# A change to a kernel

A Trainium2 kernel in raw Bass. Each change is traced through the code before it is run; then its result is given, and at the end why.

## The inputs

From the reference program:

~~~python
kernel_name = 'mk_perceiver_d1_seqx_r8_75bda9'
~~~

The reference program's inputs, by name, type and shape:

~~~text
x: float32 [16, 64, 128]
ctx_1024: float32 [16, 1601, 128]
L0_xattn_ln1_g: float32 [128]
L0_xattn_ln1_b: float32 [128]
L0_xattn_ln2_g: float32 [128]
L0_xattn_ln2_b: float32 [128]
L0_xattn_Wq: float32 [128, 1024]
L0_xattn_Wkv: float32 [128, 2048]
L0_xattn_Wo: float32 [1024, 128]
L0_attn_Wq: float32 [256, 128]
L0_attn_Wk: float32 [256, 128]
L0_attn_Wv: float32 [256, 128]
L0_attn_Wo: float32 [128, 256]
L0_attn_lq1: float32 [16, 8]
L0_attn_lk1: float32 [16, 8]
L0_attn_lq2: float32 [16, 8]
L0_attn_lk2: float32 [16, 8]
L0_attn_rms_scale: float32 [16]
L0_ffn_gate_w: float32 [8, 128]
L0_ffn_gate_b: float32 [8]
L0_ffn_expert_w: float32 [8, 128, 128]
L0_ffn_expert_b: float32 [8, 128]
~~~

## The kernel

This version passes the check below. Parts that the changes do not touch are left out, as marked.

~~~python
import concourse.bass as bass
from concourse import mybir
from contextlib import ExitStack
F32 = mybir.dt.float32
F16 = mybir.dt.float16
BF16 = mybir.dt.bfloat16
ALU = mybir.AluOpType
ACT = mybir.ActivationFunctionType
AX = mybir.AxisListType
B, NQ, D = 16, 64, 128
NCTX = 1601
H, DH = 16, 64
# ... lines 13 to 28 left out
TB = 8
SH, SD = 16, 8
NE = 8
class Turn:
    def __init__(self, off):
        self.off = off
    def plus(self, d):
        return Turn(self.off + d)
    def times(self, per, add=0):
        return per * self.off + add
class Signal:
    def __init__(self, sem, per=1, start=0):
        self.sem, self.per, self.start = sem, per, start
# ... lines 42 to 51 left out
def some(first, count):
    return [("m", n) for n in range(first, first + count)]
# ... lines 54 to 111 left out
def perceiver(nc, x, ctx_in, ln1_g, ln1_b, ln2_g, ln2_b, Wq, Wkv, Wo, aWq, aWk, aWv, aWo,
              lq1, lk1, lq2, lk2, rms_scale, gate_w, gate_b, expert_w, expert_b, out):
    es = ExitStack()
    with es:
        def sb(name, shape, dt=F32):
            return es.enter_context(nc.sbuf_tensor(name, shape, dt))
        def sem(name, per=1, start=0):
            return Signal(es.enter_context(nc.semaphore(name)), per, start)
        ident = sb("ident", [128, 128])
        ident16 = sb("ident16", [128, 128], F16)
# ... lines 122 to 127 left out
        def part(start, size, dt=F32):
            v = region[:, start:start + size]
            return v if dt == F32 else v.bitcast(dt)
        wqT = part(0, 1024).rearrange("p (n d) -> p n d", d=128)
        wkT = part(1024, 2048).rearrange("p (n d) -> p n d", d=256)
        wo_sb = part(3072, 1024).rearrange("p (n d) -> p n d", d=128)
        G = part(4096, 4096).rearrange("p (h c) -> p h c", h=H)
        wvT = part(8192, 2048).rearrange("p (n d) -> p n d", d=256)
        wo32 = [part(at, 512).rearrange("p (h c) -> p h c", h=2) for at in (2048, 2560, 7168, 7680)]
        q_hi = [part(2048 * p, 1024, F16) for p in range(2)]
        q_lo = [part(2048 * p + 1024, 1024, F16) for p in range(2)]
        p_hi = [part(4096 + 1024 * k, 512, F16) for k in range(NPB)]
        p_lo = [part(4608 + 1024 * k, 512, F16) for k in range(NPB)]
        o_sb = part(8192, 2048).rearrange("p (k n) -> p k n", k=2)
        E = [part(2048 * p, 2048).rearrange("p (g c k n) -> p g c k n", g=4, c=2, k=2) for p in range(2)]
        ET = [part(4096 + 2048 * p, 2048).rearrange("p (r h n) -> p r h n", r=4, h=4) for p in range(2)]
        prod = [part(8192 + 1024 * p, 1024).rearrange("p (e o) -> p e o", o=D) for p in range(2)]
# ... lines 145 to 147 left out
        G_hi = sb("G_hi", [128, H, 256], F16)
# ... lines 149 to 205 left out
        gw_sb = sb("gw_sb", [NE, 128])
        gwT = sb("gwT", [128, NE])
        gbias = sb("gbias", [128, NE])
        ew = sb("ew", [128, NE, 128])
        o_hi = sb("o_hi", [128, 2, COLS], F16)
        o_lo = ew[:].rearrange("p e o -> p (e o)").bitcast(F16).rearrange("p (c n) -> p c n", c=2)
        eb = sb("eb", [NE, 128])
        inv_dram = nc.dram_tensor("inv_dram", (2, COLS), F32, kind="Internal").ap()
        S = es.enter_context(nc.psum_tensor("S", [128, 4, 512], F32))
        OA = es.enter_context(nc.psum_tensor("OA", [128, 2, 512], F32))
        WW = es.enter_context(nc.psum_tensor("WW", [128, 2, 512], F32))
        W = [WW[:, k, :] for k in range(2)]
# ... lines 218 to 318 left out
        fold_banks = [W[0][:, 0:256], W[1][:, 0:256], OA[:, 0, 0:256], OA[:, 1, 0:256]]
# ... lines 320 to 323 left out
        def wo_slice(t, g):
            first, _ = wo_heads(g)
# ... lines 326 to 330 left out
        AMAX_OUT = [(S[0:1, 3, 0:128], S[:, 3, 256:257]), (OA[0:1, 0, 0:256], OA[:, 1, 0:2])]
        def largest_turned(pe, k):
            pe.wait_ge(amax_rdy.sem, k + 1)
            row, _ = AMAX_OUT[k]
# ... lines 335 to 339 left out
        def largest_spread(pe, k):
            _, column = AMAX_OUT[k]
# ... lines 342 to 344 left out
        def largest_of_rows(dve, k):
            dve.wait_ge(amax_row.sem, k + 1)
            row, _ = AMAX_OUT[k]
# ... lines 348 to 414 left out
        def left_copied(eng, copy, turn):
# ... lines 416 to 418 left out
            copy(left_pT[:], W[BANK[("left_turned", 0)]][0:16, 0:128]).then_inc(free["left_turned"].sem, 1)
        def latent_outputs(eng, copy, turn):
# ... lines 421 to 423 left out
            for k in range(2):
                copy(o_sb[:, 1, k * HALF:(k + 1) * HALF], W[BANK[("ol", k)]]).then_inc(free["ol"].sem, 1)
# ... lines 426 to 430 left out
                vec.tensor_tensor(o_sb[:, 1, cols], o_sb[:, 1, cols], rb[:, cols], ALU.mult)\
                  .then_inc(o_normed.sem, 1)
        def outputs_low(eng, vec, turn):
            for k in range(2):
                cols = slice(k * HALF, (k + 1) * HALF)
                eng.wait_ge(o_hi_done.sem, o_hi_done.upto(turn, k))
                for j in ((slice(0, 1), slice(1, 2)) if turn is LAST else (slice(0, 2),)):
                    ins = vec.tensor_tensor(o_lo[:, j, cols], o_sb[:, j, cols], o_hi[:, j, cols], ALU.subtract)
                ins.then_inc(o_split.sem, 1)
        Qs = [sb(f"Qs{p}", [128, 2, 128]) for p in range(2)]
        Kx = [sb(f"Kx{p}", [128, 2, 4, 128]) for p in range(2)]
        VW = SD * 2 + 1
        Vb = [sb(f"Vb{p}", [128, 2, SH, 2, VW]) for p in range(2)]
        amx = sb("amx", [128, 32])
        arc = sb("arc", [128, 2, 16])
        t12 = sb("t12", [128, 2, 16, 16])
        Ob = sb("Ob", [128, 256])
        Osq = sb("Osq", [128, 256])
        Oc = sb("Oc", [128, 256])
        oms = sb("oms", [128, 3, SH])
        OcT = sb("OcT", [128, 2, 128])
        lg = sb("lg", [128, 10, TB, NE])
        g1 = sb("g1", [128, 4, TB])
        rank = sb("rank", [128, NE])
        ln = sb("ln", [128, TB + 1, 4])
        ln_st = sb("ln_st", [128, 6])
        gT = part(7168, 1024)[0:NE, :]
        xb = attnT[:].rearrange("p (t d) -> p t d", d=D)
        ta = {n: sem("ta_" + n, {"et": 4, "et_out": 4, "scores": 2, "shifted": 2, "exp": 2, "max": 2}.get(n, 1)) for n in (
            "x1t", "h", "ht", "hcopy",
            "projqk", "projv", "q", "kx", "vb", "scores", "max", "shifted", "exp", "et", "et_out", "pv",
            "r", "r2", "t12", "ob", "sq", "ms", "ms2", "ms3", "oc",
            "side0", "side0_out", "side1", "side1_out", "var", "rstd", "h2",
            "gexp_in", "gexp", "gates", "gates_t", "gt")}
        ex_mm, ex_bias, ex_xb, ex_scaled, ex_summed, ex_even, ex_odd, ex_out = (
            sem("ex_" + n) for n in ("mm", "bias", "xb", "scaled", "summed", "even", "odd", "out"))
        tail_pool = sem("tail_pool")
        wt_t, wt_c = sem("wt_t"), sem("wt_c")
        lam_in, lam_exp = sem("lam_in"), sem("lam_exp")
        vb_clear = sem("vb_clear")
        ex_read = sem("ex_read")
        LAST = Turn(B - 1)
        LAST_OUT = {("pj", k): OA[:, 1, :] for k in range(2)}
        EARLY = TB - 1
# ... lines 475 to 480 stand in the diff
            return Turn(n - 1)
        def early_bank(k):
            return W[k][:, 0:128 * (4 if k == 0 else EARLY - 4)]
        def early_x1(pe):
            for k in range(2):
                for t in range(4 * k, min(4 * k + 4, EARLY)):
                    ins = nc.tensor.transpose(W[k][:, 128 * (t % 4):128 * (t % 4) + 128],
                                              attnT[:, 128 * t:128 * t + 128], ident[:])
            ins.then_inc(ta["x1t"].sem, 1)
        def early_sums(dve, k):
            if k == 0:
                wait(dve, "x1t", Turn(0))
                dve.wait_ge(ld_res.sem, 16)
                dve.wait_ge(split.sem, split.upto(LAST, GROUPS - 1))
            tiles = xres[:, 4 * k:min(4 * k + 4, EARLY), :].rearrange("p t d -> p (t d)")
            return nc.vector.tensor_tensor(tiles, early_bank(k), tiles, ALU.add)
        def early_variances(dve, link, u):
            if u == X1_AT:
                early_sums(dve, 0)
                early_sums(dve, 1).then_inc(x1_read.sem, 1)
                dve.wait_ge(x1_read.sem, 1)
                for t in range(0, 3):
                    nc.vector.bn_stats(st[:, t, :], xres[:, t, :])
            if u == X1_AT + 1:
                for t in range(3, EARLY):
                    ins = nc.vector.bn_stats(st[:, t, :], xres[:, t, :])
                link(ins)
                stats_combine(128, EARLY, link).then_inc(var_rdy.sem, 1)
        def early_columns(pe):
            wait(pe, "h", Turn(0))
            for k in range(2):
                for t in range(4 * k, min(4 * k + 4, EARLY)):
                    ins = nc.tensor.transpose(W[k][:, 128 * (t % 4):128 * (t % 4) + 128], hn[:, t, :], ident[:])
            ins.then_inc(ta["ht"].sem, 1)
        def early_columns_out(act):
            wait(act, "ht", Turn(0))
            act.wait_ge(pv_done.sem, pv_done.upto(LAST.plus(-1), TILES - 1))
            for k in range(2):
                w = 128 * (4 if k == 0 else EARLY - 4)
                ins = nc.scalar.copy(hT[:, 512 * k:512 * k + w], early_bank(k))
            ins.then_inc(ta["hcopy"].sem, 1)
        def inverse_deviation(pool, n):
            pool.wait_ge(var_rdy.sem, n + 1)
            w = TB if n == 0 else EARLY
# ... lines 525 to 563 left out
        def ones_of_values(pool, count):
            for p in range(2):
                ins = nc.gpsimd.memset(Vb[p][:].rearrange("p j h a d -> p (j h a d)"), 0.0)
            for e in range(NE):
                ins = nc.gpsimd.memset(rank[:, e:e + 1], float(NE - e))
            ins.then_inc(pool_link.sem, 1)
            count += 1
            for a in range(2):
                pool.wait_ge(pool_link.sem, count)
# ... lines 573 to 575 left out
                count += 1
            pool.wait_ge(pool_link.sem, count)
            nc.gpsimd.memset(mhalf[:, 0:1], -0.5).then_inc(vb_clear.sem, 1)
            pool.wait_ge(vb_clear.sem, 1)
        SMALL_OUT = [OA[:, 0, :], OA[:, 1, :], W[1][:, 0:NE]]
        def small_weights_tensor(pe, g):
# ... lines 582 to 594 left out
            if g == 2:
                pe.wait_ge(free["q"].sem, free["q"].upto(Turn(0), 3))
                ins = nc.tensor.transpose(w, gw_sb[:], ident[0:NE, 0:NE])
# ... lines 598 to 614 left out
        def wait(eng, name, turn):
            eng.wait_ge(ta[name].sem, ta[name].upto(turn))
# ... lines 617 to 622 left out
        def side_out(item, turn):
            if turn is LAST and item in LAST_OUT:
                return LAST_OUT[item]
            return W[BANK[item]]
# ... lines 627 to 638 left out
        def tail_vector(dve, link):
# ... lines 640 to 649 left out
            def combine(t):
# ... lines 651 to 658 left out
                nc.vector.tensor_tensor(t12[:], pv[:, :, :, 0:2 * SD], bc(arc[:], 2 * SD), ALU.mult)\
                  .then_inc(ta["t12"].sem, 1)
                wait(dve, "t12", t)
                if not first(t):
                    wait(dve, "oc", t.plus(-1))
                v = t12[:].rearrange("p c (n a) d -> p (c n) a d", a=2)
# ... lines 665 to 681 left out
            def side_reads(n):
                wait(dve, "side1", side(n))
                if n <= TB:
                    x_ = xres[:, n - 1, :]
                    ins = nc.vector.tensor_tensor(x_, OA[:, 1, 0:128], x_, ALU.add)
                if n == X1_SIDE:
                    x_ = xres[:, EARLY, :]
                    ins = nc.vector.tensor_tensor(x_, OA[:, 1, 256:384], x_, ALU.add)
                for k, t in enumerate(h2_tiles(n)):
                    ins = nc.vector.tensor_tensor(lg[:, 0, t, :], OA[:, 1, 128 + NE * k:128 + NE * k + NE], gbias[:],
                                                  ALU.add)
                ins.then_inc(ta["side1_out"].sem, 1)
                wait(dve, "side1_out", side(n))
                if n <= TB:
                    ln_statistics(link, n - 1)
                if n == X1_SIDE:
                    ln_statistics(link, TB)
            def gating(g):
# ... lines 700 to 702 left out
                rk = rank[:].unsqueeze(1).to_broadcast([128, n, NE])
                def largest(src, dst, tmp, mxi, m2i):
                    link(nc.vector.tensor_reduce(G1(mxi), src, AX.X, ALU.max))
                    link(nc.vector.tensor_tensor(tmp, src, bc(G1(mxi), NE), ALU.is_equal))
                    link(nc.vector.tensor_tensor(tmp, tmp, rk, ALU.mult))
                    link(nc.vector.tensor_reduce(G1(m2i), tmp, AX.X, ALU.max))
                    link(nc.vector.tensor_tensor(dst, tmp, bc(G1(m2i), NE), ALU.is_equal))
                def first_choice():
                    largest(L(0), L(1), L(2), 0, 1)
                    nc.vector.tensor_tensor(L(8), L(0), bc(G1(0), NE), ALU.subtract).then_inc(ta["gexp_in"].sem, 1)
                    link(nc.vector.scalar_tensor_tensor(L(3), L(1), -3e38, L(0), ALU.mult, ALU.add))
                def second_choice():
# ... lines 715 to 720 left out
                    nc.vector.tensor_tensor(L(7), L(6), bc(G1(2), NE), ALU.mult).then_inc(ta["gates"].sem, 1)
                    wait(dve, "gates", Turn(g))
                return first_choice, second_choice
            def weigh_experts(t, first, stop):
                if first == 0:
                    dve.wait_ge(ex_mm.sem, t + 1)
                for e in range(first, stop):
                    acc = xres[:, t, :] if e == 0 else xb[:, t, :]
                    ins = nc.vector.scalar_tensor_tensor(xb[:, t, :], expert_banks(t)[e // 4][:, D * (e % 4):D * (e % 4) + D],
                                                         lg[:, 7, t, e:e + 1], acc, ALU.mult, ALU.add)
                    if e < NE - 1:
                        link(ins)
                    else:
                        ins.then_inc(ex_read.sem, 1)
                        dve.wait_ge(ex_read.sem, t // 2 + 1)
            def close_experts(t):
                dve.wait_ge(ex_bias.sem, t + 1)
                nc.vector.tensor_tensor(xb[:, t, :], W[t % 2][:, 0:128], xb[:, t, :], ALU.add).then_inc(ex_odd.sem, 1)
            def add_bias(t):
                dve.wait_ge(ex_bias.sem, t + 1)
                nc.vector.tensor_tensor(xb[:, t, :], W[t % 2][:, 0:128], xres[:, t, :], ALU.add).then_inc(ex_xb.sem, 1)
            maxima(Turn(0), 0)
            maxima(Turn(0), 1)
            for m in range(TB):
                t = Turn(m)
                if m > 0:
                    combine(t.plus(-1))
                if m > 1:
                    side_reads(m - 1)
                if m + 1 < TB:
                    maxima(t.plus(1), 0)
                if m + 2 < TB:
                    keys(dve, t.plus(2), W[0][:, 256:512])
                if m == TB - 1:
                    first0, second0 = gating(0)
                    first0()
                if m > 0:
                    group_norm(t.plus(-1))
                if m > 1:
                    ln_normalise(dve, m - 2).then_inc(ta["h2"].sem, 1)
                if m - 1 == X1_SIDE:
                    ln_normalise(dve, TB).then_inc(ta["h"].sem, 1)
                if m + 1 < TB:
                    maxima(t.plus(1), 1)
                if m == 0:
                    reciprocals(dve, LAST)
            first1, second1 = gating(1)
            combine(Turn(TB - 1))
            side_reads(TB - 1)
            second0()
            group_norm(Turn(TB - 1))
            ln_normalise(dve, TB - 2).then_inc(ta["h2"].sem, 1)
            weigh_experts(1, 0, 4)
            side_reads(TB)
            weigh_experts(1, 4, 6)
            ln_normalise(dve, TB - 1).then_inc(ta["h2"].sem, 1)
            weigh_experts(1, 6, NE)
            add_bias(0)
            close_experts(1)
            side_reads(SIDES)
            first1()
            second1()
            add_bias(2)
            weigh_experts(3, 0, NE)
            close_experts(3)
            weigh_experts(5, 0, NE)
            add_bias(4)
            close_experts(5)
            weigh_experts(7, 0, 4)
            add_bias(6)
            weigh_experts(7, 4, NE)
            close_experts(7)
        def tail_gpsimd(pool):
            def inverse_rms(t):
                wait(pool, "ms2", t)
                nc.gpsimd.tensor_tensor(oms[:, 2, :], oms[:, 1, :], mhalf[:], ALU.pow).then_inc(ta["ms3"].sem, 1)
            denominators(pool, nc.gpsimd, LAST)
            inverse_rms(Turn(0))
            normalise_outputs(pool, nc.gpsimd, LAST)
            outputs_low(pool, nc.gpsimd, LAST)
            for n in range(1, TB):
                inverse_rms(Turn(n))
                ln_deviation(pool, n - 1)
                if n == X1_SIDE:
                    ln_deviation(pool, TB)
            ln_deviation(pool, TB - 1)
            n = 0
            for t in range(0, TB, 2):
                pool.wait_ge(ex_scaled.sem, t // 2 + 1)
                pr = prod[t // 2 % 2]
                for m in (4, 2, 1):
                    n += 1
                    nc.gpsimd.tensor_tensor(pr[:, 0:m, :], pr[:, 0:m, :], pr[:, m:2 * m, :], ALU.add)\
                      .then_inc(tail_pool.sem, 1)
                    pool.wait_ge(tail_pool.sem, n)
                pool.wait_ge(ex_xb.sem, t // 2 + 1)
                nc.gpsimd.tensor_tensor(xb[:, t, :], xb[:, t, :], pr[:, 0, :], ALU.add).then_inc(ex_even.sem, 1)
        def queries(act, t, src):
            wait(act, "projqk", t)
            nc.scalar.copy(Qs[t.off % 2][:].rearrange("p c n -> p (c n)"), src).then_inc(ta["q"].sem, 1)
        def values(act, t, src):
            wait(act, "projv", t)
            if first(t):
                act.wait_ge(vb_clear.sem, 1)
            if t.off >= 2:
                wait(act, "pv", t.plus(-2))
            v = src.rearrange("p (j h d) -> p j h d", j=2, h=SH)
            for a in range(2):
                r = slice(64 * a, 64 * a + 64)
                ins = nc.scalar.copy(Vb[t.off % 2][r, :, :, a, 0:2 * SD], v[r])
            ins.then_inc(ta["vb"].sem, 1)
        def tail_scalar(act, outputs, outputs_high, projected):
            def exp(t, k):
                act.wait_ge(ta["shifted"].sem, ta["shifted"].upto(t, k))
                e = E[t.off % 2][:, 2 * k:2 * k + 2].rearrange("p g c k n -> p (g c k n)")
                nc.scalar.activation(e, e, ACT.Exp, scale=SD ** -0.5).then_inc(ta["exp"].sem, 1)
            def weights(t, r):
                act.wait_ge(ta["et"].sem, ta["et"].upto(t, r))
                if t.off >= 2 and r == 0:
                    wait(act, "pv", t.plus(-2))
                nc.scalar.copy(ET[t.off % 2][:, r].rearrange("p h n -> p (h n)"), OA[:, r % 2, :])\
                  .then_inc(ta["et_out"].sem, 1)
            def side_copies(n):
                wait(act, "side0", side(n))
                if n <= TB:
                    ins = nc.scalar.copy(OcT[:].rearrange("p c n -> p (c n)"), OA[:, 0, 0:256])
                if n == H_SIDE:
                    ins = nc.scalar.copy(hT[:, 128 * EARLY:128 * TB], OA[:, 0, 384:512])
                if h2_tiles(n):
                    t, w = h2_tiles(n)[0], 128 * len(h2_tiles(n))
                    ins = nc.scalar.copy(hT[:, 128 * t:128 * t + w], OA[:, 0, 256:256 + w])
                ins.then_inc(ta["side0_out"].sem, 1)
            def gate_exponentials(g):
                wait(act, "gexp_in", Turn(g))
                lo, n = GATES[g][0], len(GATES[g])
                nc.scalar.activation(lg[:, 9, lo:lo + n, :], lg[:, 8, lo:lo + n, :], ACT.Exp).then_inc(ta["gexp"].sem, 1)
            def gate_columns(g):
                wait(act, "gates_t", Turn(g))
                for bank, at, t, n in gate_places(g):
                    ins = nc.scalar.copy(gT[:, 128 * t:128 * (t + n)], W[bank][0:NE, at:at + 128 * n])
                ins.then_inc(ta["gt"].sem, 1)
            def scale_experts(t):
                act.wait_ge(ex_mm.sem, t + 1)
                if t >= 4:
                    act.wait_ge(ex_even.sem, t // 2 - 1)
                for e in range(NE):
# ... lines 867 to 874 left out
            for m in range(TB):
# ... lines 876 to 885 left out
                if m + 2 < TB:
                    queries(act, t.plus(2), W[0][:, 0:256])
                if 0 < m < TB - 1:
                    values(act, t.plus(1), W[1])
# ... lines 890 to 899 left out
            wait(act, "gates", Turn(0))
# ... lines 901 to 903 left out
            side_copies(SIDES)
# ... lines 905 to 907 left out
            wait(act, "gates", Turn(1))
            gate_columns(1)
            scale_experts(6)
        def project(t, dst):
            for k in range(2):
                for c in range(2):
                    o = 256 * k + 128 * c
                    ins = nc.tensor.matmul(dst[:, o:o + 128], wqkT[:, k, c, :], tile_cols(hT, t), start=True, stop=True)
            ins.then_inc(ta["projqk"].sem, 1)
        def project_values(t, dst):
            for j in range(2):
                cols = hT[:, 128 * t.off + 64 * j:128 * t.off + 64 * j + 64]
                for a in range(2):
                    ins = nc.tensor.matmul(dst[64 * a:64 * a + 64, 256 * j:256 * j + 256], cols, wvaT[:],
                                           start=True, stop=True)
            ins.then_inc(ta["projv"].sem, 1)
        def expert_banks(t):
            if t == 5:
                return [OA[:, k, :] for k in range(2)]
# ... lines 927 to 929 left out
        def tail_tensor(pe, side_item, weigh):
            mm = nc.tensor.matmul
            def self_scores(t, k):
# ... lines 933 to 938 left out
                for g in (2 * k, 2 * k + 1):
                    mm(S[:, g, :], identb[:], mask[:].unsqueeze(1).to_broadcast([128, 8, NQ]),
                       start=True, stop=False)
                for c in range(2):
                    for j in range(2):
                        for g in (2 * k, 2 * k + 1):
                            r = slice(32 * g, 32 * g + 32)
                            ins = mm(S[64 * j:64 * j + 64, g, 256 * c:256 * c + 256],
# ... lines 947 to 949 left out
            def transpose_exponentials(t, r):
# ... lines 951 to 954 left out
                for h in range(4):
                    ins = nc.tensor.transpose(OA[:, r % 2, 128 * h:128 * h + 128], E[t.off % 2][:, r, h // 2, h % 2, :],
                                              ident[:])
                ins.then_inc(ta["et"].sem, 1)
            def weigh_values(t):
                wait(pe, "vb", t)
                if more(t):
                    wait(pe, "vb", t.plus(1))
                if t.off + 2 < TB:
                    wait(pe, "kx", t.plus(2))
                for r in range(4):
                    pe.wait_ge(ta["et_out"].sem, ta["et_out"].upto(t, r))
                    for h in range(4):
                        c, n = h // 2, 2 * r + h % 2
                        for j in range(2):
                            ins = mm(W[c][64 * j:64 * j + 64, 2 * VW * n:2 * VW * n + 2 * VW],
                                     ET[t.off % 2][:, r, h, 64 * j:64 * j + 64],
                                     Vb[t.off % 2][:, j, 8 * c + n].rearrange("p a d -> p (a d)"),
                                     start=True, stop=True)
                ins.then_inc(ta["pv"].sem, 1)
            def side_transposes(n):
                if n <= TB:
                    wait(pe, "oc", Turn(n - 1))
                    for c in range(2):
                        ins = nc.tensor.transpose(OA[:, 0, 128 * c:128 * c + 128], Oc[:, 128 * c:128 * c + 128], ident[:])
                for k, t in enumerate(h2_tiles(n)):
                    wait(pe, "h2", Turn(t))
                    ins = nc.tensor.transpose(OA[:, 0, 256 + 128 * k:384 + 128 * k], hn[:, t, :], ident[:])
                if n == H_SIDE:
                    wait(pe, "h", Turn(1))
                    ins = nc.tensor.transpose(OA[:, 0, 384:512], hn[:, EARLY, :], ident[:])
                ins.then_inc(ta["side0"].sem, 1)
            def side_products(n):
                wait(pe, "side0_out", side(n))
                if n == PJ_SIDE:
                    pe.wait_ge(free["pj"].sem, free["pj"].upto(LAST))
                if n > TB - 1:
                    wait(pe, "side1_out", side(n - 1))
                if n <= TB:
                    for c in range(2):
                        ins = mm(OA[:, 1, 0:128], OcT[:, c, :], woaT[:, c, :], start=(c == 0), stop=(c == 1))
                if n == X1_SIDE:
                    ins = nc.tensor.transpose(OA[:, 1, 256:384], attnT[:, 128 * EARLY:128 * TB], ident[:])
                for k, t in enumerate(h2_tiles(n)):
                    ins = mm(OA[:, 1, 128 + NE * k:128 + NE * k + NE], hT[:, 128 * t:128 * t + 128], gwT[:],
                             start=True, stop=True)
                ins.then_inc(ta["side1"].sem, 1)
            def experts(t):
                if t == 0:
                    pe.wait_ge(ld_ew.sem, 16)
                if t < 2:
                    pe.wait_ge(ta["shifted"].sem, ta["shifted"].upto(Turn(TB - 1), t))
                elif t == 5:
                    wait(pe, "side1_out", side(SIDES))
                elif t % 2 == 0:
                    pe.wait_ge(ex_scaled.sem, t // 2)
                else:
                    pe.wait_ge(ex_read.sem, 1 if t == 3 else 2)
                for c in range(2):
                    ins = mm(expert_banks(t)[c], hT[:, 128 * t:128 * t + 128],
                             ew[:, 4 * c:4 * c + 4, :].rearrange("p e o -> p (e o)"), start=True, stop=True)
                ins.then_inc(ex_mm.sem, 1)
            def expert_bias(t):
                if t >= 2:
                    done = ex_odd if t % 2 else ex_xb
                    pe.wait_ge(done.sem, t // 2)
                mm(W[t % 2][:, 0:128], gT[:, 128 * t:128 * t + 128], eb[:], start=True, stop=True)\
                    .then_inc(ex_bias.sem, 1)
            def gate_transposes(g):
                wait(pe, "gates", Turn(g))
                if g == 0:
                    wait(pe, "t12", Turn(TB - 1))
                if g == 1:
                    pe.wait_ge(ex_xb.sem, 2)
                for bank, at, t, n in gate_places(g):
                    for k in range(n):
# ... lines 1031 to 1036 stand in the diff
            self_scores(Turn(0), 1)
            weigh(LAST, LAT - 1)
            wait(pe, "vb", Turn(1))
            weigh(LAST, LAT)
            for m in range(TB):
                t = Turn(m)
                if m > 1:
                    side_transposes(m - 1)
                if m - 1 == PJ_SIDE:
                    side_item(("pj", 0), LAST)
                    side_item(("pj", 1), LAST)
                if m + 1 < TB:
                    self_scores(t.plus(1), 0)
                if m > 1:
                    side_products(m - 1)
                if m == 0:
                    pe.wait_ge(oa_free.sem, oa_free.upto(LAST))
                    pe.wait_ge(free["ol"].sem, free["ol"].upto(LAST, 1))
                else:
                    wait(pe, "t12", t.plus(-1))
                if m + 2 < TB:
                    project(t.plus(2), W[0])
                if 0 < m < TB - 1:
                    project_values(t.plus(1), W[1])
                transpose_exponentials(t, 0)
                if m > 1:
                    wait(pe, "side1_out", side(m - 1))
                transpose_exponentials(t, 1)
                if m + 1 < TB:
                    self_scores(t.plus(1), 1)
                transpose_exponentials(t, 2)
                transpose_exponentials(t, 3)
                weigh_values(t)
            side_transposes(TB - 1)
# ... lines 1071 to 1079 stand in the diff
            expert_bias(1)
            side_transposes(SIDES)
            side_products(SIDES)
            experts(3)
            expert_bias(2)
            expert_bias(3)
            experts(4)
            experts(5)
            gate_transposes(1)
            experts(6)
            wait(pe, "gt", Turn(1))
            expert_bias(4)
            expert_bias(5)
            experts(7)
            expert_bias(6)
            expert_bias(7)
        block = es.enter_context(nc.Block())
        @block.sync
        def _(sp):
            with nc.allow_non_contiguous_dma(reason="columns of gains and biases"):
                for k, v in enumerate((ln1_g, ln1_b, ln2_g, ln2_b)):
                    sp.dma_start(grow[0:1, k, :], v.rearrange("(o n) -> o n", o=1)).then_inc(ld_gb.sem, 16)
            sp.dma_start(lx[:], x.rearrange("(t j) q d -> (j q) t d", j=2)).then_inc(ld_x.sem, 16)
            load_raw(sp, Turn(0))
            sp.dma_start(wo_sb[:], Wo.rearrange("(n p) d -> p n d", p=128)).then_inc(ld_wo.sem, 16)
            sp.dma_start(wkv_sb[:, H * DH:2 * H * DH], Wkv[:, H * DH:2 * H * DH]).then_inc(ld_wv.sem, 16)
            load_raw(sp, Turn(1))
            for k, wt in enumerate((aWq, aWk)):
                sp.dma_start(wqk_sb[:, k], wt.rearrange("(c p) d -> p c d", p=128)).then_inc(ld_a.sem, 16)
            sp.dma_start(wv_sb[:], aWv.rearrange("(c p) d -> p c d", p=128)).then_inc(ld_a.sem, 16)
            sp.dma_start(woa_sb[:], aWo).then_inc(ld_a.sem, 16)
            for k, v in enumerate((lq1, lk1, lq2, lk2)):
                sp.dma_start(lv[:, k, :], v.rearrange("h (o d) -> o (h d)", o=1).to_broadcast([128, 128]))\
                  .then_inc(ld_a.sem, 16)
            with nc.allow_non_contiguous_dma(reason="one scale per row"):
                for h in range(8):
                    sp.dma_start(rmsc[16 * h:16 * h + 16, :], rms_scale.rearrange("(p o) -> p o", o=1))\
                      .then_inc(ld_a.sem, 16)
            sp.dma_start(gw_sb[:], gate_w).then_inc(ld_a.sem, 16)
            sp.dma_start(gbias[:], gate_b.rearrange("(o e) -> o e", o=1).to_broadcast([128, NE])).then_inc(ld_a.sem, 16)
            sp.dma_start(eb[:], expert_b).then_inc(ld_a.sem, 16)
            transposes(sp, Turn(0))
            left_columns(sp, Turn(0))
            load_raw(sp, Turn(2))
            sp.wait_ge(lk_done.sem, 1)
            for k in range(2):
                sp.dma_start(lk_even[k][NQ:128], lk[k][0:NQ]).then_inc(ld_lk.sem, 16)
            for b in range(B):
                if b + 1 < B:
                    transposes(sp, Turn(b + 1))
# ... lines 1130 to 1146 left out
        def _(dve):
# ... lines 1148 to 1191 left out
            link(nc.vector.tensor_copy(gb[:], OA[:, 0, 0:4]))
# ... lines 1193 to 1254 left out
            for k in range(2):
                dve.wait_ge(g_hi_rdy.sem, k + 1)
                nc.vector.scalar_tensor_tensor(chunk(G_lo, k), chunk(G, k), sigma[:, 1:2], chunk(G_hi, k),
                                               ALU.mult, ALU.subtract).then_inc(g_rdy.sem, 1)
            amax_values(0)
            def wo_scale():
                dve.wait_ge(amax_all.sem, 2)
                _, column = AMAX_OUT[1]
# ... lines 1263 to 1274 left out
            def queries_low(turn, c):
# ... lines 1276 to 1278 left out
                nc.vector.tensor_tensor(q_lo[p][:, cols], W[BANK[("q", c)]], q_hi[p][:, cols], ALU.subtract)\
                  .then_inc(free["q"].sem, 1)
            def maxima(turn, n):
# ... lines 1282 to 1286 left out
                nc.vector.tensor_reduce(mx[:, r, c:c + 1], W[BANK[("m", n)]][:, 0:width], AX.X, ALU.max)\
# ... lines 1288 to 1297 left out
            def left_scores(turn):
                dve.wait_ge(pe_item["left_scores"].sem, pe_item["left_scores"].upto(turn))
                parts = W[BANK[("left_scores", 0)]][:, 0:32].rearrange("p (r c) -> p r c", c=4)[:, :, 0:3]
# ... lines 1301 to 1305 left out
            def slot(b, prep=True, post=True, stats=True):
                nxt = b.plus(1)
                tile = 0
                for u in range(UNITS):
# ... lines 1310 to 1343 left out
                    if b is LAST and u == TILE0_AT:
                        keys(dve, Turn(0), W[0][:, 256:512])
                    if b is LAST and u == KEYS1_AT:
                        keys(dve, Turn(1), W[0][:, 256:512])
# ... lines 1348 to 1376 left out
        def _(pool):
# ... lines 1378 to 1389 left out
            nc.gpsimd.tensor_copy(ident16[:], ident[:]).then_inc(consts.sem, 1)
# ... lines 1391 to 1467 left out
            for k in range(2, 4):
                pool.wait_ge(g_hi_rdy.sem, k + 1)
                nc.gpsimd.tensor_tensor(chunk(G_lo, k), chunk(G, k), chunk(G_hi, k), ALU.subtract)\
# ... lines 1471 to 1510 left out
        def _(act):
            act.dma_start(wq_sb, Wq).then_inc(ld_wq.sem, 16)
            act.dma_start(wkv_sb[:, 0:H * DH], Wkv[:, 0:H * DH]).then_inc(ld_wk.sem, 16)
            def evict(n):
                act.wait_ge(pe_w.sem, n + 1)
                if n < FOLDS:
                    hp, kind = n // 2, n % 2
                    dst = (wqT[:, hp, :], wkT[:, hp, :])[kind]
                    ins = nc.scalar.copy(dst, fold_bank(n)[:, 128:256] if kind == 0 else fold_bank(n))
# ... lines 1520 to 1532 left out
            def evict_values(k):
                act.wait_ge(v_folded.sem, k + 1)
                nc.scalar.copy(wvT[:, 2 * k:2 * k + 2].rearrange("p n c -> p (n c)"), OA[:, k % 2, :])\
# ... lines 1536 to 1543 left out
            def map_high(k):
                if k < 2:
                    ins = nc.scalar.activation(chunk(G_hi, k), chunk(G, k), ACT.Copy, scale=sigma[:, 1:2])
                else:
                    act.wait_ge(g_scaled.sem, k - 1)
                    ins = nc.scalar.copy(chunk(G_hi, k), chunk(G, k))
                ins.then_inc(g_hi_rdy.sem, 1)
            def output_map_out(g):
# ... lines 1552 to 1558 left out
                nc.scalar.activation(wo32[g % 4].rearrange("p h c -> p (h c)"), OA[:, g % 2, :], ACT.Copy,
# ... lines 1560 to 1566 left out
            def queries_high(turn, c):
                act.wait_ge(pe_item["q"].sem, pe_item["q"].upto(turn, c))
                p = turn.off % 2
                nc.scalar.copy(q_hi[p][:, c * HALF:(c + 1) * HALF], W[BANK[("q", c)]]).then_inc(q_hi_done.sem, 1)
            def shift_row(turn, k):
                act.wait_ge(pe_item["mt"].sem, pe_item["mt"].upto(turn, k))
                nc.scalar.copy(q_hi[turn.off % 2][0:1, k * HALF:(k + 1) * HALF], W[BANK[("mt", k)]][0:1, :])\
# ... lines 1574 to 1588 left out
            def outputs(turn):
# ... lines 1590 to 1592 left out
                nc.scalar.copy(o_sb[:, 0, :], OA[:].rearrange("p a n -> p (a n)")).then_inc(oa_free.sem, 1)
            def projected(turn):
                act.wait_ge(pe_item["pj"].sem, pe_item["pj"].upto(turn))
                dst = attnT[:, 64 * turn.off:64 * turn.off + 64]
                nc.scalar.activation(dst, side_out(("pj", 0), turn)[:, 0:NQ], ACT.Copy, scale=wscale[:, 1:2])\
# ... lines 1598 to 1616 left out
            def slot(b, prep=True, post=True, stats=True):
                old = b.plus(-1)
                for u in range(UNITS):
# ... lines 1620 to 1633 left out
                    if b is LAST and u == TILE0_AT:
                        queries(act, Turn(0), W[0][:, 0:256])
                        values(act, Turn(0), W[1])
                    if b is LAST and u == KEYS1_AT:
                        queries(act, Turn(1), W[0][:, 0:256])
                    if b is LAST and u == VALUES1_AT:
                        values(act, Turn(1), W[1])
# ... lines 1641 to 1675 left out
        def _(pe):
            mm = nc.tensor.matmul
            pe.wait_ge(warm.sem, 1)
            for _ in range(WARM):
                mm(S[:, 3, :], ones[:], ones[:].unsqueeze(1).to_broadcast([128, 4, 128]), start=True, stop=True)
            pe.wait_ge(ld_gb.sem, 64)
            pe.wait_ge(consts.sem, 1)
            for k in range(4):
                ins = nc.tensor.transpose(OA[:, 0, k:k + 1], grow[0:1, k, :], ident[0:1, 0:1])
            ins.then_inc(gains_t.sem, 1)
            pe.wait_ge(folded.sem, 1)
            for n in range(FOLDS):
# ... lines 1688 to 1693 left out
                mm(fold_bank(n), w, fold[:].rearrange("p k d -> p (k d)"), start=True, stop=True)\
# ... lines 1695 to 1700 left out
            for n in range(FOLDS, FOLDS + H):
# ... lines 1702 to 1704 left out
                mm(fold_bank(n), wqT[r, h // 2, :], wkT[r, h // 2, :], start=True, stop=True).then_inc(pe_w.sem, 1)
            def fold_values(k):
# ... lines 1707 to 1710 left out
                for j in range(2):
                    at = H * DH + 128 * (2 * k + j)
                    ins = mm(OA[:, k % 2, 256 * j:256 * j + 256], wkv_sb[:, at:at + 128],
# ... lines 1714 to 1721 left out
            def output_maps(i):
# ... lines 1723 to 1725 left out
                for j in range(2):
                    for c in (0, 128):
                        for g in (2 * i, 2 * i + 1):
                            h = wo_heads(g)[j]
                            r = slice(64 * (h % 2), 64 * (h % 2) + 64)
                            ins = mm(OA[:, g % 2, 256 * j + c:256 * j + c + 128], wvT[r, h // 2, c:c + 128],
                                     wo_sb[r, h // 2, :], start=True, stop=True)
                ins.then_inc(wo_mapped.sem, 1)
            def first_maxima(n):
# ... lines 1735 to 1744 left out
                if k == 0:
                    for c in range(2):
                        ins = mm(bank[:, c, :], rows, xT_hi[0][:, 512 * c:512 * c + 512], start=True, stop=True)
                else:
                    if r == 0:
                        pe.wait_ge(xt_second.sem, landed(Turn(0)))
                    mm(bank[:, 0, :], rows, xT_hi[0][:, 1024:1536], start=True, stop=True)
                    mm(bank[:, 1, 0:REST], rows, xT_hi[0][:, 1536:1536 + REST], start=True, stop=True)
                    ins = mm(bank[:, 1, REST:REST + NQ], q_hi[0][:, COLS + 128 * r:COLS + 128 * r + 128], cT_hi[0][:],
# ... lines 1754 to 1764 left out
            def side_item(item, turn):
# ... lines 1766 to 1769 left out
                if kind == "q":
                    if k == 0:
                        pe.wait_ge(curT.sem, curT.upto(turn))
                    for j in range(8):
                        h, c, dst = 8 * (k % 2) + j, 128 * (k // 2), w[:, 64 * j:64 * j + 64]
                        mm(dst, G_hi[:, h, c:c + 128], cT_hi[p][:], start=True, stop=False)
                        mm(dst, G_hi[:, h, c:c + 128], cT_lo[p][:], start=False, stop=False)
                        ins = mm(dst, G_lo[:, h, c:c + 128], cT_hi[p][:], start=False, stop=True)
                if kind == "m":
# ... lines 1779 to 1786 left out
                    if c < 3:
                        ins = mm(w, rows, xT_hi[p][:, 512 * c:512 * c + 512], start=True, stop=True)
                    else:
                        mm(w[:, 0:REST], rows, xT_hi[p][:, 1536:1536 + REST], start=True, stop=True)
                        ins = mm(w[:, REST:REST + NQ], q_hi[p][:, COLS + 128 * r:COLS + 128 * r + 128], cT_hi[p][:],
                                 start=True, stop=True)
                if kind == "left_scores":
                    for r in range(8):
                        rows = slice(128 * r, 128 * r + 128)
                        mm(w[:, 4 * r:4 * r + 2], q_hi[p][:, rows], xT[p][:, :, LEFT], start=True, stop=True)
                        ins = mm(w[:, 4 * r + 2:4 * r + 3], q_lo[p][:, rows], xT_hi[p][:, LEFT:LEFT + 1],
                                 start=True, stop=True)
                if kind == "left_turned":
# ... lines 1800 to 1802 left out
                    ins = mm(w[:, 0:128], left_p[:], ident16[:], start=True, stop=True)
                if kind == "mt":
                    pe.wait_ge(m16_done.sem, m16_done.upto(turn))
                    for j in range(4):
                        ins = mm(w[:, 128 * j:128 * j + 128], m16[:, 4 * k + j:4 * k + j + 1].to_broadcast([128, 128]),
                                 ident16[:], start=True, stop=True)
                if kind == "pj":
                    pe.wait_ge(o_split.sem, o_split.upto(turn, 1))
                    for n in range(H * k, H * k + H):
# ... lines 1812 to 1814 left out
                        mm(w[:, 0:NQ], whi, ohi, start=n == 0, stop=False)
                        mm(w[:, 0:NQ], whi, olo, start=False, stop=False)
                        ins = mm(w[:, 0:NQ], wlo, ohi, start=False, stop=n == 2 * H - 1)
                if item != ("pj", 0):
                    ins.then_inc(pe_item[kind].sem, 1)
            def scores(turn, u):
# ... lines 1821 to 1837 left out
                for k in range(2):
                    if u == 0 and k == 1:
                        pe.wait_ge(free["mt"].sem, free["mt"].upto(turn, 1))
                    for r, hi, lo, qc in keys_of:
                        mm(banks[r, k, :], hi, q_hi[p][:, cols(qc, k)], start=True, stop=False)
                for k in range(2):
                    for r, hi, lo, qc in keys_of:
                        mm(banks[r, k, :], hi, q_lo[p][:, cols(qc, k)], start=False, stop=False)
                if u == LAT:
                    for k in range(2):
                        mm(banks[KEPT:128, k, :], first_row[:], q_hi[p][:, cols(0, k)], start=False, stop=False)
                for k in range(2):
                    for r, hi, lo, qc in keys_of:
                        ins = mm(banks[r, k, :], lo, q_hi[p][:, cols(qc, k)], start=False, stop=True)
                ins.then_inc(s_done.sem, 1)
            def weigh(turn, u):
# ... lines 1854 to 1858 left out
                outs = [OA[:, k, :] for k in range(2)]
                if u < LAT:
                    parts = [(slice(0, 128), xk_hi[p][:, u, :], xk_lo[p][:, u, :], outs, first, last)]
                else:
# ... lines 1863 to 1866 left out
                    parts = [(tok, xk_hi[p][tok, u, :], xk_lo[p][tok, u, :], outs, first, last),
                             (own, ck_hi[p][own], ck_lo[p][own], [W[BANK[("ol", k)]] for k in range(2)], True, True)]
                ph, pl = p_hi[kb], p_lo[kb]
                cols = [slice(HALF * k, HALF * k + HALF) for k in range(2)]
                for k in range(2):
                    for r, hi, lo, dst, first, last in parts:
                        mm(dst[k], hi, ph[r, cols[k]], start=first, stop=False)
                for k in range(2):
                    for r, hi, lo, dst, first, last in parts:
                        mm(dst[k], hi, pl[r, cols[k]], start=False, stop=False)
                for k in range(2):
                    for r, hi, lo, dst, first, last in parts:
                        ins = mm(dst[k], lo, ph[r, cols[k]], start=False, stop=last)
                ins.then_inc(pv_done.sem, 1)
            def weigh_left(turn):
                pe.wait_ge(left_x_in[turn.off % 2].sem, raw_loaded(turn))
                pe.wait_ge(left_row_in.sem, turn.times(48, 48))
                for k in range(2):
                    mm(OA[:, k, :], left_x[turn.off % 2][:], left_row[:, HALF * k:HALF * k + HALF],
                       start=False, stop=False)
            def slot(b, prep=True, post=True):
# ... lines 1888 to 1905 left out
                for u in range(UNITS):
# ... lines 1907 to 1925 left out
                    if b is LAST and u == TILE0_AT:
                        wait(pe, "hcopy", Turn(0))
                        project(Turn(0), W[0])
                        project_values(Turn(0), W[1])
                    if b is LAST and u == KEYS1_AT:
                        wait(pe, "kx", Turn(0))
                        project(Turn(1), W[0])
                    if b is LAST and u == VALUES1_AT:
                        wait(pe, "vb", Turn(0))
                        project_values(Turn(1), W[1])
# ... lines 1936 to 1987 left out
~~~

## The check

Each version is built for the chip and then run in the instruction-level simulator with its race detector on. The run must end, and the outputs must be finite and agree with the reference within bounds. A version can fail by a data race, a semaphore race, a deadlock, NaN or inf, wrong values, a read of memory that it has not written, or a refusal by the build. The simulator fills memory that was never written with NaN and refuses most reads of bytes that still belong to an earlier tile.

## Change 1, to the kernel above

~~~diff
--- before.py
+++ after.py
@@ -475,6 +475,7 @@
         X1_AT, H_AT, TILE0_AT, KEYS1_AT, VALUES1_AT = 3, 8, 9, 10, 11
         PJ_SIDE, X1_SIDE, H_SIDE, SIDES = 2, 3, 4, TB + 1
         GATES = (range(0, 5), range(5, TB))
+        UNREAD = (16, 6)
         def h2_tiles(n):
             return {TB: (), SIDES: (TB - 2, TB - 1)}.get(n, (n - 2,) if n >= 2 else ())
         def side(n):
@@ -1031,6 +1032,9 @@
                         ins = nc.tensor.transpose(W[bank][0:NE, at + 128 * k:at + 128 * k + 128], lg[:, 7, t + k, :],
                                                   ident[:])
                 ins.then_inc(ta["gates_t"].sem, 1)
+            def unread_products(count):
+                for _ in range(count):
+                    mm(W[1][:, 256:512], ident16[:], G_hi[:, 0, :], start=True, stop=True)
             pe.wait_ge(lo_done.sem, lo_done.upto(LAST, LAT - 1))
             self_scores(Turn(0), 0)
             pe.wait_ge(lo_done.sem, lo_done.upto(LAST, LAT))
@@ -1071,9 +1075,12 @@
             experts(0)
             side_products(TB - 1)
             experts(1)
+            wait(pe, "t12", Turn(TB - 1))
+            unread_products(UNREAD[0])
             side_transposes(TB)
             gate_transposes(0)
             side_products(TB)
+            unread_products(UNREAD[1])
             experts(2)
             wait(pe, "gt", Turn(0))
             expert_bias(0)
~~~

### Trace

1. The diff, hunk by hunk.
- Hunk 1 adds `UNREAD = (16, 6)`, a plain tuple.
- Hunk 2 adds `unread_products(count)`: `count` matmuls into `W[1][:, 256:512]`, stationary `ident16`, moving `G_hi[:, 0, :]`, start and stop both set, no increment.
- Hunk 3 adds, after `experts(1)`, a wait on `t12` of Turn(7) and 16 products. After `side_products(TB)` it adds 6 more, before `experts(2)`.

2. Are the operands legal and written? `ident16` is [128,128] F16, filled by `tensor_copy(ident16[:], ident[:])`. `G_hi` is [128,16,256] F16 with its own `sb` allocation, filled by `map_high`. Contraction is 128 and output is 128 x 256 fp32, which is 1 KiB in one 2 KiB bank. Both operands were used by every `q` item, so the bytes exist long before the tail. This closes.

3. Can the added wait hang? `combine(Turn(7))` increments `t12` after reading `pv`, and `pv` comes from `weigh_values(Turn(7))`, the last call of the PE loop, already issued. On DVE, `combine(Turn(TB - 1))` stands before `side_reads(TB - 1)` and needs nothing that PE issues after the new wait. `gate_transposes(0)` already waits for the same `t12`. No cycle appears, and no semaphore gains an increment.

4. First group, 16 products. Who else holds W[1]? `weigh_values` wrote `W[c]`, with columns up to 34*7+34 = 272 in each bank, so 256:272 overlaps the new target. Its last reader is the `t12` multiply on `pv`, and the wait covers that multiply. The next user of the bank is `gate_transposes(0)` on PE itself. The Trainium skill's TensorE page says matmuls start and complete in program order, so write against write is settled.

5. Could the first group disturb accumulation? `start=True` clears written bits of the whole bank. PV products each have start and stop set and have already been consumed, and later transposes and bias products accumulate nothing across instructions. Values survive this.

6. Second group, 6 products. Which banks hold the gates of group 0? `GATES[0]` is `range(0, 5)`: five transposes of 128 columns each, 5*128 = 640 columns. One bank holds 512 fp32, and `W` has only indices 0 and 1. Whatever `gate_places(0)` returns (its lines are left out), at least 128 columns must lie in W[1] if the five tiles keep separate columns, as the copy `W[bank][0:NE, at:at + 128 * n]` indicates. So ACT reads W[1], partitions 0:8, after `gates_t`.

7. What releases that bank? `gate_columns(0)` increments `gt`. PE's sequence is now `gate_transposes(0)`, `side_products(TB)`, `unread_products(6)`, `experts(2)`, `wait(pe, "gt", Turn(0))`. The 6 products write W[1] before the `gt` wait. In the earlier order the first PE write there was `expert_bias(1)`, behind that wait.

8. Does another wait order it? `side_products(8)` waits `side0_out` of 8 and `side1_out` of 7. The second is DVE work. The first is ACT's `side_copies(8)`, which would cover the gate copy only if ACT placed `gate_columns(0)` ahead of it. PE issues `side_transposes(8)` before `gate_transposes(0)`, and the visible second half has `wait(act, "gates", Turn(1))` directly followed by `gate_columns(1)`. The exact ACT lines are left out, so this escape is not excluded, but nothing printed supports it. No `gt` wait precedes the products.

9. Do different columns help? If the fifth tile sits at columns 0:128, the products at 256:512 share no bytes with it. The Trainium skill's PSUM page says a TensorE write and a ScalarE read of one bank and quadrant collide even at disjoint columns. Partitions 0:8 lie in quadrant 0, which the 128-partition products also write. Byte separation does not close the place.

10. Later uses: `experts(2)` waits `ex_scaled`, and `expert_bias(1)` writes `W[1][:, 0:128]` after the 6 products on the same queue. DVE's `close_experts(1)` waits `ex_bias`. These are ordered.

11. Weighing: operands, the hang question and the first group close. The second group writes the bank of the fifth gate tile while ACT's copy of it is held by no visible wait. The expected first failure is an unordered PE write against ACT read in PSUM bank W[1]. Remaining doubt lies in the hidden ACT order and in how bank sharing is judged.

Verdict before the run: it fails with a data race (chance of passing: 36 in 100).

### Result

The version failed with a data race.

~~~text
PsumBankConflict: PSUM bank conflict (core 0): Activation READ(WW) and the earlier PE WRITE(WW) both use PSUM bank 7, partitions 0-31, and nothing orders them: the earlier instruction is PE instruction #7666 and engine Activation is only synchronized with PE instructions through #7658.
Prior Instruction I-15253 :  PE Matmult out=[dt.float32@WW_set+768:[[1024, 128], [1, 256]]] in=[dt.float16@G_hi_set:[[4096, 128], [1, 256]], dt.float16@ident16_set:[[128, 128], [1, 128]]] start_tensor_calc=True stop_tensor_calc=True tile_size=(128, 128) tile_position=(0, 0) 
Current Instruction I-5897 : ACT TensorCopy out=[dt.float32@region_set+7680:[[10240, 8], [1, 128]]] in=[dt.float32@WW_set+640:[[1024, 8], [1, 128]]]  update:S[ta_gt]++1
~~~

## Trying a fix

Step 7 found this fault: WW+768 is the second group's target, W[1][:, 256:512] (PE #7666), while ACT's ta_gt copy reads WW+640, W[1][0:8, 128:256], into gT column 512. ACT's knowledge of PE ends at #7658; the products must follow the gt wait.

~~~diff
--- before.py
+++ after.py
@@ -1081,7 +1081,7 @@
             gate_transposes(0)
             side_products(TB)
+            wait(pe, "gt", Turn(0))
             unread_products(UNREAD[1])
             experts(2)
-            wait(pe, "gt", Turn(0))
             expert_bias(0)
             expert_bias(1)
~~~

The reported copy itself increments gt, so the moved wait puts all six products behind that read. The new risk is a deadlock if ACT needs experts(2) before the copy. The message argues against it: ACT depends on PE only through #7658, before the products and therefore before experts(2). Both bias products remain behind the wait. A second, hidden conflict in W[1] looks unlikely, since expert_bias(1) follows on PE. Chance of passing: 93 in 100.

The patched version passed the check.

The run confirms that waiting for `gt` ahead of the second group removes the conflict without a deadlock; it was not run on a chip. The patch cures the fault and keeps both groups. `experts(2)` now stands behind that wait too. Whether it could run before the gate copy ended earlier is open: it already waits for `ex_scaled`, and the lines that set ACT's order of `gate_columns(0)` and `scale_experts(0)` are left out. Moving only the six products to just after the old wait would also put them behind the copy; that was not run.

## Why change 1 failed

The deciding rule is the message's bank conflict check, and the Trainium skill's PSUM page agrees: a bank is guarded by bank and quadrant, not by address.

Before the change, PE's first write to that bank after `gate_transposes(0)` was `expert_bias(1)`, protected by `wait(pe, "gt", Turn(0))`.

On a chip, overlapping accesses raise `PSUM_COLLISION` and mostly spoil the read. No run shows the overlap in time there.

The trace in hindsight. The trace's verdict was right, by the real cause. Steps 6 and 7 decided it, and step 9 rightly refused to let separate columns close the place.

Step 2 is false where it says "Both operands were used by every `q` item": `q` items read `G_hi` with `cT_hi` and `cT_lo`; `ident16` is read by the `mt` and `left_turned` items.

Step 9's conditional 0:128 is 128:256 in the message, still disjoint from 256:512. Step 8 left open that ACT's order might cover the copy; the message closes that. The patched version passed, so the copy needs nothing from `experts(2)`.

To carry over. When a matmul is added where ScalarE or VectorE may still be accessing a PSUM bank, compare bank and quadrant, not columns. Where both are shared, check that some wait orders the new write after that access.
